# A change to a kernel

A Trainium2 kernel in Tile for eight cores. Each change is traced through the code before it is run; then its result is given, and at the end why.

## The inputs

From the reference program:

~~~python
kernel_name = 'mk_adj_resnorm_d4_adj_r2_9e31ba'
~~~

The reference program's inputs, by name, type and shape, before any split over the cores:

~~~text
x: bfloat16 [4096, 64]
adj: bfloat16 [4096, 4096]
L0_gnn_W: bfloat16 [64, 64]
L0_gnn_b: bfloat16 [64]
L1_gnn_W: bfloat16 [64, 64]
L1_gnn_att_self: bfloat16 [8, 8]
L1_gnn_att_neigh: bfloat16 [8, 8]
L1_gnn_bias: bfloat16 [8, 8]
L2_gnn_weight: bfloat16 [4, 64, 64]
~~~

## The kernel

This version passes the check below.

~~~python
from concourse import mybir, bass
BF = mybir.dt.bfloat16
F32 = mybir.dt.float32
AF = mybir.ActivationFunctionType
ALU = mybir.AluOpType
AX = mybir.AxisListType
ET = mybir.EngineType
CORES = [list(range(8))]
RCL = 1.0e13
N_ACT, N_POOL = 100, 40
EVACS = {2 * k + 1: (3 + (k + 1) // 2, (k + 1) % 2) for k in range(9)}
DMA_JT = [jt for jt in range(3, 32) if jt % 4 != 1]
FILL_AHEAD, ADD_AHEAD = 7, 4
EARLY = {jt: 1 for jt in DMA_JT if jt < 8}
BIG = 1.0e30
N_SAFE = 30.0
def input_shard_spec():
    return {"x": (("core_a", "core_b", "hbm"), None)}
def plan_units():
    plan, a_done, p_done = [], 0, 0
    for jt in range(32):
        a_want = 4 if jt < 4 or jt > 30 else 16 + (N_ACT - 20) * (jt - 3) / 27 - a_done
        n_act = max(0, min(4, round(a_want)))
        a_done += n_act
        p_want = N_POOL * min(1.0, (jt + 1.5) / 28) - p_done
        n_pool = max(0, min(4, round(p_want))) if jt < 29 else 0
        p1 = min(n_pool, 4 - n_act)
        p0 = 0 if jt in DMA_JT else n_pool - p1
        p_done += p0 + p1
        plan.append((n_act, p0, p1))
    return plan
def kernel(tc, ins, outs):
    nc = tc.nc
    x, adj, out = ins["x"], ins["adj"], outs[0]
    V, S, G, T, SP = nc.vector, nc.scalar, nc.gpsimd, nc.tensor, nc.sync
    with tc.sbuf_pool(name="big", bufs=1) as big, tc.sbuf_pool(name="small", bufs=1) as sm, \
         tc.psum_pool(name="pa", bufs=1) as psa, tc.psum_pool(name="pb", bufs=5) as psb, \
         tc.manual_schedule(engines={ET.PE, ET.DVE, ET.Activation, ET.Pool, ET.SP}):
        wf_cm = tc.sbuf_pool(name="wf", bufs=1)
        wfp = wf_cm.__enter__()
        acp_cm = tc.sbuf_pool(name="acp", bufs=1)
        acp = acp_cm.__enter__()
        S.preload_act_table_set("natural_log_exp_and_others")
        a_n = [big.tile([128, 4, 512], BF, name=f"a_n{R}") for R in range(8)]
        at = [big.tile([128, 4, 512], BF, name=f"at{R}") for R in range(8)]
        ac = [acp.tile([128, 4, 512], BF, name=f"ac{R}") for R in range(8)]
        pid = SP.partition_id()
        adjc = adj[:, bass.ds(pid * 512, 512)].rearrange("(r p t) j -> p r t j", p=128, t=4)
        adjr = adj[bass.ds(pid * 512, 512), :].rearrange("(p t) j -> p t j", t=4)
        xb0 = sm.tile([128, 4, 64], BF, name="xb0")
        S.dma_start(out=xb0[:], in_=x[:, :].rearrange("(p t) f -> p t f", t=4))
        w0 = sm.tile([64, 64], BF, name="w0")
        S.dma_start(out=w0[:], in_=ins["L0_gnn_W"][:, :])
        w1 = sm.tile([64, 80], BF, name="w1")
        S.dma_start(out=w1[:, 0:64], in_=ins["L1_gnn_W"][:, :])
        for R in range(8):
            SP.dma_start(out=ac[R][:], in_=adjc[:, R, :, :])
        for R in range(2):
            SP.dma_start(out=a_n[R][:], in_=adjr[:, :, R * 512:(R + 1) * 512])
        asn = sm.tile([64, 2], BF, name="asn")
        G.dma_start(out=asn[:, 0:1], in_=ins["L1_gnn_att_self"][:, :].rearrange("h d -> (h d)").unsqueeze(1))
        G.dma_start(out=asn[:, 1:2], in_=ins["L1_gnn_att_neigh"][:, :].rearrange("h d -> (h d)").unsqueeze(1))
        b0 = sm.tile([128, 64], BF, name="b0")
        G.dma_start(out=b0[:], in_=ins["L0_gnn_b"][:].unsqueeze(0).to_broadcast((128, 64)))
        b1 = sm.tile([1, 64], BF, name="b1")
        G.dma_start(out=b1[:], in_=ins["L1_gnn_bias"][:, :].rearrange("h d -> (h d)").unsqueeze(0))
        w2 = sm.tile([128, 4, 64], BF, name="w2")
        for half in range(2):
            G.dma_start(out=w2[64 * half:64 * half + 64, :, :], in_=ins["L2_gnn_weight"][:, :, :].rearrange("k i o -> i k o"))
        ident = sm.tile([128, 128], BF, name="ident")
        V.memset(ident[:], 1.0)
        hm = sm.tile([64, 8], F32, name="hm")
        V.memset(hm[:], 1.0)
        G.affine_select(out=ident[:], in_=ident[:], pattern=[[-1, 128]], compare_op=ALU.is_equal, fill=0.0, base=0, channel_multiplier=1)
        G.affine_select(out=hm[:], in_=hm[:], pattern=[[-8, 8]], compare_op=ALU.is_ge, fill=0.0, base=0, channel_multiplier=1)
        G.affine_select(out=hm[:], in_=hm[:], pattern=[[8, 8]], compare_op=ALU.is_ge, fill=0.0, base=7, channel_multiplier=-1)
        eps = sm.tile([128, 1], F32, name="eps")
        V.memset(eps[:], 1e-5)
        nbig = sm.tile([128, 1], F32, name="nbig")
        V.memset(nbig[:], -BIG)
        ones = sm.tile([128, 128], BF, name="ones")
        V.memset(ones[:], 1.0)
        zeros = sm.tile([128, 512], BF, name="zeros")
        V.memset(zeros[:], 0.0)
        sel = sm.tile([128, 4, 9], BF, name="sel")
        V.tensor_copy(out=sel[:], in_=ident[:].rearrange("p (q e) -> p q e", q=4)[:, :, 0:9])
        xwf = sm.tile([128, 4, 64], F32, name="xwf")
        xg = [[sm.tile([128, 8, 2, 64], BF, name=f"xg{i}{hf}") for hf in range(2)] for i in range(3)]
        xo = sm.tile([128, 8, 4, 64], BF, name="xo")
        gth = sm.tile([128, 8, 4, 8], BF, name="gth")
        gv = sm.tile([128, 8, 4, 145], BF, name="gv")
        def half(tl, hf):
            return tl[:, 2 * hf:2 * hf + 2, :]
        pools = [sm]
        def small(name, shape, dt=F32):
            return pools[-1].tile(shape, dt, name=name)
        wcount = [0]
        def warm(n):
            if n <= 0:
                return
            wcount[0] += 1
            pw = psb.tile([128, 512], F32, name="pt")
            for _ in range(n):
                T.matmul(pw[:], lhsT=ident[:], rhs=zeros[:], start=True, stop=True)
        def ln_stats(xin, st, mv):
            for t in range(4):
                V.bn_stats(out=st[:, t, :], in_=xin[:, t, :])
            for t in range(4):
                V.bn_aggr(out=mv[:, t, :], in_=st[:, t, :])
        def ln_rstd(mv, rs):
            S.activation(out=rs[:], in_=mv[:, :, 1], func=AF.Ln, bias=eps[:])
            S.activation(out=rs[:], in_=rs[:], func=AF.Exp, scale=-0.5)
        def ln_apply(xin, mean, rs, o, hf):
            for t in (2 * hf, 2 * hf + 1):
                V.tensor_scalar(out=o[:, t, :], in0=xin[:, t, :], scalar1=mean(t), scalar2=rs[:, t:t + 1], op0=ALU.subtract, op1=ALU.mult)
        shared = [gth[:], gv[:], xo[:]] + [g[:] for pair in xg for g in pair]
        with tc.collective(replica_groups=CORES, shared_outs=shared, sems=15) as cc:
            sems = list(cc.sems)
            def ag(o, i):
                s = sems.pop()
                inc = cc.remote_dma_broadcast_einops(o, i, remote_sem=s, repeat="R P T F -> S P R T F")
                cc.wait_inc(s, inc, acquire=[o])
            pwt = psa.tile([64, 64], BF, name="b0")
            T.transpose(pwt[:], w1[:, 0:64], ident[0:64, 0:64])
            wt = small("wt", [64, 64], BF)
            V.tensor_copy(out=wt[:], in_=pwt[:])
            pxt = psa.tile([64, 512], BF, name="b0")
            for t in range(4):
                T.transpose(pxt[:, t * 128:(t + 1) * 128], xb0[:, t, :], ident[:])
            xt0 = small("xt0", [64, 512], BF)
            V.tensor_copy(out=xt0[:], in_=pxt[:])
            pxw = psa.tile([128, 4, 64], F32, name="b1")
            for t in range(4):
                T.matmul(pxw[:, t, :], lhsT=xt0[:, t * 128:(t + 1) * 128], rhs=w0[:], start=True, stop=True)
            V.tensor_copy(out=xwf[:], in_=pxw[:])
            asel = small("asel", [64, 16], BF)
            V.tensor_tensor(out=asel[:, 0:8], in0=hm[:], in1=asn[:, 0:1].to_broadcast((64, 8)), op=ALU.mult)
            V.tensor_tensor(out=asel[:, 8:16], in0=hm[:], in1=asn[:, 1:2].to_broadcast((64, 8)), op=ALU.mult)
            pwa = psa.tile([64, 16], F32, name="b1")
            T.matmul(pwa[:], lhsT=wt[:], rhs=asel[:], start=True, stop=True)
            V.tensor_copy(out=w1[:, 64:80], in_=pwa[:])
            wrep = small("wrep", [64, 8, 128], BF)
            V.tensor_copy(out=wrep[:], in_=w1[:, 64:72].unsqueeze(2).to_broadcast((64, 8, 128)))
            b1x = small("b1x", [1, 4, 80], BF)
            V.memset(b1x[:], 0.0)
            V.tensor_copy(out=b1x[:, :, 0:64], in_=b1[:].unsqueeze(1).to_broadcast((1, 4, 64)))
            wc01 = small("wc01", [128, 64], BF)
            V.tensor_copy(out=wc01[0:64, :], in_=w2[0:64, 0, :])
            V.tensor_tensor(out=wc01[64:128, :], in0=w2[64:128, 1, :], in1=w2[64:128, 3, :], op=ALU.subtract)
            wc3 = small("wc3", [128, 64], BF)
            V.tensor_scalar(out=wc3[:], in0=w2[:, 3, :], scalar1=2.0, scalar2=None, op0=ALU.mult)
            pdeg = psa.tile([128, 4], F32, name="b2")
            T.matmul(pdeg[:], lhsT=ident[:], rhs=zeros[:, 0:4], start=True, stop=False, skip_group_check=True)
            for R in range(8):
                for u in range(4):
                    for t in range(4):
                        T.matmul(pdeg[:, t:t + 1], lhsT=ac[R][:, u, t::4], rhs=ones[:, 0:1], start=False, stop=R == 7 and u == 3, skip_group_check=True)
            deg = small("deg", [128, 4])
            msk = small("msk", [128, 4])
            dinv = small("dinv", [128, 4])
            zb = small("zb", [128, 4, 64], BF)
            V.tensor_scalar(out=deg[:], in0=pdeg[:], scalar1=1.0, scalar2=1e-18, op0=ALU.add, op1=ALU.max)
            V.tensor_scalar(out=msk[:], in0=pdeg[:], scalar1=-1.0, scalar2=None, op0=ALU.is_gt)
            S.activation(out=deg[:], in_=deg[:], func=AF.Ln)
            S.activation(out=deg[:], in_=deg[:], func=AF.Exp, scale=-0.5)
            V.tensor_tensor(out=xwf[:], in0=xwf[:], in1=msk[:].unsqueeze(2).to_broadcast((128, 4, 64)), op=ALU.mult)
            for hf in range(2):
                V.tensor_tensor(out=half(zb, hf), in0=half(xwf, hf), in1=deg[:, 2 * hf:2 * hf + 2].unsqueeze(2).to_broadcast((128, 2, 64)), op=ALU.mult)
                ag(xg[0][hf][:], half(zb, hf))
            V.tensor_tensor(out=dinv[:], in0=deg[:], in1=msk[:], op=ALU.mult)
            V.tensor_copy(out=a_n[2][:, 0, 0:1], in_=zb[:, 2, 0:1])
            for R in range(2, 8):
                SP.dma_start(out=a_n[R][:], in_=adjr[:, :, R * 512:(R + 1) * 512])
            def transposes(R, engs):
                for h2 in range(2):
                    pt = psb.tile([128, 2, 512], BF, name="pt")
                    for u in range(2):
                        for t in range(4):
                            T.transpose(pt[:, u, t * 128:(t + 1) * 128], a_n[R][:, t, 2 * h2 + u::4], ident[:])
                    if engs[h2] == "v":
                        V.tensor_copy(out=at[R][:, 2 * h2:2 * h2 + 2, :], in_=pt[:])
                    else:
                        S.copy(out=at[R][:, 2 * h2:2 * h2 + 2, :], in_=pt[:])
            for R in range(2):
                transposes(R, "va")
            wtiles = {}
            def new_fill(jt):
                wtiles[jt, 0] = wfp.tile([128, 4, 512], BF, name="wf", bufs=9)
                return wtiles[jt, 0]
            def minus_big(eng, jt, w, q):
                if eng is V:
                    V.tensor_scalar(out=w[:, q, :], in0=at[jt // 4][:, jt % 4, :], scalar1=1.0, scalar2=BIG, op0=ALU.subtract, op1=ALU.mult)
                else:
                    S.activation(out=w[:, q, :], in_=at[jt // 4][:, jt % 4, :], func=AF.Identity, scale=BIG, bias=nbig[:])
            for jt, by_act in EARLY.items():
                w = new_fill(jt)
                for q in range(4):
                    minus_big(S if q < by_act else V, jt, w, q)
            psum0 = [psa.tile([128, 2, 64], F32, name=f"b{1 + k}") for k in range(2)]
            for k in range(2):
                T.matmul(psum0[k][:].rearrange("p t f -> p (t f)"), lhsT=ident[:], rhs=half(zb, k).rearrange("p t f -> p (t f)"), start=True, stop=False, skip_group_check=True)
            for hf in range(2):
                for t in range(4):
                    for R in range(8):
                        for u in range(2):
                            T.matmul(psum0[t // 2][:, t % 2, :], lhsT=ac[R][:, 2 * hf + u, t::4], rhs=xg[0][hf][:, R, u, :], start=False, stop=hf == 1 and R == 7 and u == 1, skip_group_check=True)
            acp_cm.__exit__(None, None, None)
            h0 = small("h0", [128, 4, 64])
            x1b = small("x1b", [128, 4, 64], BF)
            x1f = small("x1f", [128, 4, 64])
            st0, mv0, rs0 = small("st0", [128, 4, 6]), small("mv0", [128, 4, 2]), small("rs0", [128, 4])
            def tr_half(R, h2, eng):
                pt = psb.tile([128, 2, 512], BF, name="pt")
                for u in range(2):
                    for t in range(4):
                        T.transpose(pt[:, u, t * 128:(t + 1) * 128], a_n[R][:, t, 2 * h2 + u::4], ident[:])
                (V.tensor_copy if eng == "v" else S.copy)(out=at[R][:, 2 * h2:2 * h2 + 2, :], in_=pt[:])
            for hf in range(2):
                V.tensor_tensor(out=half(h0, hf), in0=psum0[hf][:], in1=dinv[:, 2 * hf:2 * hf + 2].unsqueeze(2).to_broadcast((128, 2, 64)), op=ALU.mult)
                if hf:
                    V.bn_aggr(out=mv0[:, 0, :], in_=st0[:, 0, :])
                V.tensor_tensor(out=half(h0, hf), in0=half(h0, hf), in1=b0[:].unsqueeze(1).to_broadcast((128, 2, 64)), op=ALU.add)
                if hf:
                    V.bn_aggr(out=mv0[:, 1, :], in_=st0[:, 1, :])
                V.scalar_tensor_tensor(out=half(h0, hf), in0=half(h0, hf), scalar=0.0, in1=half(xb0, hf), op0=ALU.max, op1=ALU.add)
                for t in (2 * hf, 2 * hf + 1):
                    V.bn_stats(out=st0[:, t, :], in_=h0[:, t, :])
            for t in (2, 3):
                V.bn_aggr(out=mv0[:, t, :], in_=st0[:, t, :])
            tr_half(2, 0, "a")
            ln_rstd(mv0, rs0)
            tr_half(2, 1, "a")
            tr_half(3, 0, "a")
            acc = [psa.tile([128, 512], F32, name=("b0", "b1")[g]) for g in range(2)]
            for g in range(2):
                T.matmul(acc[g][:], lhsT=ident[:], rhs=zeros[:], start=True, stop=False, skip_group_check=True)
            po = psa.tile([128, 4, 72], F32, name="b2")
            T.matmul(po[:].rearrange("p t f -> p (t f)"), lhsT=ident[:], rhs=zeros[:, 0:288], start=True, stop=False, skip_group_check=True)
            pxt1 = psb.tile([64, 512], BF, name="pt")
            xt1 = small("xt1", [64, 512], BF)
            pf = psb.tile([128, 4, 80], F32, name="pt")
            T.matmul(pf[:].rearrange("p t f -> p (t f)"), lhsT=ones[0:1, :], rhs=b1x[:].rearrange("p t f -> p (t f)"), start=True, stop=False, skip_group_check=True)
            for hf in range(2):
                ln_apply(h0, lambda t: mv0[:, t, 0:1], rs0, x1b, hf)
                for t in (2 * hf, 2 * hf + 1):
                    T.transpose(pxt1[:, t * 128:(t + 1) * 128], x1b[:, t, :], ident[:])
            for hf in range(2):
                V.tensor_copy(out=xt1[:, 256 * hf:256 * hf + 256], in_=pxt1[:, 256 * hf:256 * hf + 256])
                for t in (2 * hf, 2 * hf + 1):
                    T.matmul(pf[:, t, :], lhsT=xt1[:, t * 128:(t + 1) * 128], rhs=w1[:], start=False, stop=True, skip_group_check=True)
            beta, rr, thf = small("beta", [128, 4, 8]), small("rr", [128, 4, 8]), small("thf", [128, 4, 8])
            payt = small("payt", [128, 4, 8], BF)
            payv = small("payv", [128, 4, 145], BF)
            ag(xo[:], x1b[:])
            S.activation(out=thf[:], in_=pf[:, :, 72:80], func=AF.Exp, scale=-0.8)
            S.activation(out=beta[:], in_=pf[:, :, 72:80], func=AF.Exp)
            S.activation(out=rr[:], in_=pf[:, :, 64:72], func=AF.Exp, scale=0.8)
            V.tensor_scalar(out=payt[:], in0=thf[:], scalar1=-1.0, scalar2=None, op0=ALU.mult)
            ag(gth[:], payt[:])
            diag = small("diag", [128, 4, 4, 128], BF)
            def make_diag(k):
                if k >= 2:
                    G.tensor_tensor(out=diag[:, :, k, :], in0=ident[:].unsqueeze(1).to_broadcast((128, 4, 128)), in1=rr[:, :, 4 + k:5 + k].to_broadcast((128, 4, 128)), op=ALU.mult)
                    return
                for t in range(4):
                    V.tensor_scalar(out=diag[:, t, k, :], in0=ident[:], scalar1=rr[:, t, 4 + k:5 + k], scalar2=None, op0=ALU.mult)
            rb = [sm.tile([128, 4, 512], BF, name=f"rb{g}") for g in range(2)]
            def rb_pe(g, q):
                pr = psb.tile([128, 512], F32, name="pt")
                T.matmul(pr[:], lhsT=wrep[:, 4 * g + q, :], rhs=xt1[:], start=True, stop=True)
                S.activation(out=rb[g][:, q, :], in_=pr[:], func=AF.Exp, scale=0.8)
            def rb_clamp(g):
                V.tensor_scalar(out=rb[g][:], in0=rb[g][:], scalar1=RCL, scalar2=1.0 / RCL, op0=ALU.min, op1=ALU.max)
            for q in range(4):
                rb_pe(0, q)
            for q in range(4):
                rb_pe(1, q)
            payV = payv[:, :, 0:72].rearrange("p t (h e) -> p t h e", e=9)
            payD = payv[:, :, 72:144].rearrange("p t (h e) -> p t h e", e=9)
            fv = pf[:, :, 0:64].rearrange("p t (h d) -> p t h d", d=8)
            V.tensor_tensor(out=payV[:, :, :, 0:8], in0=fv, in1=beta[:].unsqueeze(3).to_broadcast((128, 4, 8, 8)), op=ALU.mult)
            V.tensor_copy(out=payV[:, :, :, 8], in_=beta[:])
            V.tensor_scalar(out=rr[:], in0=rr[:], scalar1=RCL, scalar2=1.0 / RCL, op0=ALU.min, op1=ALU.max)
            make_diag(0)
            make_diag(1)
            big_n, flag = small("big_n", [128, 4, 8]), small("flag", [1, 1], mybir.dt.int32)
            flag_p = small("flag_p", [128, 1], BF)
            S.activation(out=big_n[:], in_=pf[:, :, 72:80], func=AF.Square)
            V.tensor_reduce(out=payv[:, :, 144], in_=big_n[:], axis=AX.X, op=ALU.max)
            G.tensor_tensor(out=payD, in0=payV, in1=thf[:].unsqueeze(3).to_broadcast((128, 4, 8, 9)), op=ALU.mult)
            ag(gv[:], payv[:])
            make_diag(2)
            make_diag(3)
            rb_clamp(0)
            wk_cm = tc.sbuf_pool(name="work", bufs=1)
            wk = wk_cm.__enter__()
            gthv = gth[:].rearrange("p r t h -> p (r t) h")
            def dve_ts(jt, g, qs):
                w = wtiles[jt, g]
                for q in qs:
                    src = w if g == 0 and jt in DMA_JT else rb[g]
                    V.tensor_scalar(out=w[:, q, :], in0=src[:, q, :], scalar1=gthv[:, jt, 4 * g + q:4 * g + q + 1], scalar2=0.0, op0=ALU.add, op1=ALU.max)
            def mask(jt, g, npool, n):
                w = wtiles[jt, g]
                a = at[jt // 4][:, jt % 4, :].unsqueeze(1)
                if npool:
                    G.tensor_tensor(out=w[:, 0:npool, :], in0=w[:, 0:npool, :], in1=a.to_broadcast((128, npool, 512)), op=ALU.mult)
                if n > npool:
                    V.tensor_tensor(out=w[:, npool:n, :], in0=w[:, npool:n, :], in1=a.to_broadcast((128, n - npool, 512)), op=ALU.mult)
            def act_unit(jt, k):
                pd = psb.tile([128, 512], F32, name="pt")
                for t in range(4):
                    T.matmul(pd[:, t * 128:(t + 1) * 128], lhsT=a_n[jt // 4][:, t, jt % 4::4], rhs=diag[:, t, k, :], start=True, stop=True)
                S.activation(out=wtiles[jt, 1][:, k, :], in_=pd[:], func=AF.Relu, bias=gthv[:, jt, 4 + k:5 + k])
            def final(jt, g):
                w = wtiles[jt, g]
                for q in range(4):
                    h = 4 * g + q
                    T.matmul(acc[g][32 * q:32 * q + 9, :], lhsT=gv[:, jt // 4, jt % 4, 9 * h:9 * h + 9], rhs=w[:, q, :], start=False, stop=False, skip_group_check=True, tile_position=(0, 32 * q))
            def delta(jt):
                for t in range(4):
                    T.matmul(po[:, t, :], lhsT=at[jt // 4][:, jt % 4, t * 128:(t + 1) * 128], rhs=gv[:, jt // 4, jt % 4, 72:144], start=False, stop=False, skip_group_check=True)
            def fill(jt):
                w = new_fill(jt)
                minus_big(V, jt, w, 0)
                SP.dma_start(out=w[:, 1:4, :], in_=w[:, 0:1, :].to_broadcast((128, 3, 512)))
            def add(jt):
                G.dma_start(out=wtiles[jt, 0][:], in_=rb[0][:], accum_op=ALU.add)
            def exact_attention():
                with tc.sbuf_pool(name="exact", bufs=1) as ex:
                    w1n = ex.tile([64, 8, 128], BF, name="w1n")
                    V.tensor_copy(out=w1n[:], in_=w1[:, 72:80].unsqueeze(2).to_broadcast((64, 8, 128)))
                    xat = ex.tile([64, 8, 512], BF, name="xat")
                    fj, nj = ex.tile([128, 8, 4, 8, 9], BF, name="fj"), ex.tile([128, 8, 4, 8], F32, name="nj")
                    V.memset(fj[:], 1.0)
                    bias = b1x[:].rearrange("p t f -> p (t f)")
                    def project(lhs):
                        pn = psb.tile([128, 4, 80], F32, name="pt")
                        T.matmul(pn[:].rearrange("p t f -> p (t f)"), lhsT=ones[0:1, :], rhs=bias, start=True, stop=False, skip_group_check=True)
                        for t in range(4):
                            T.matmul(pn[:, t, :], lhsT=lhs[:, t * 128:(t + 1) * 128], rhs=w1[:], start=False, stop=True, skip_group_check=True)
                        return pn
                    for R in range(8):
                        px = psb.tile([64, 512], BF, name="pt")
                        for t in range(4):
                            T.transpose(px[:, t * 128:(t + 1) * 128], xo[:, R, t, :], ident[:])
                        V.tensor_copy(out=xat[:, R, :], in_=px[:])
                        pn = project(xat[:, R, :])
                        for t in range(4):
                            V.tensor_copy(out=fj[:, R, t, :, 0:8], in_=pn[:, t, 0:64].rearrange("p (h d) -> p h d", d=8))
                        V.tensor_copy(out=nj[:, R, :, :], in_=pn[:, :, 72:80])
                    own = ex.tile([128, 4, 8], F32, name="own")
                    V.tensor_copy(out=own[:], in_=project(xt1)[:, :, 64:72])
                    mx = ex.tile([128, 4, 8, 8], F32, name="mx")
                    nrep = ex.tile([128, 8, 512], F32, name="nrep")
                    neg = ex.tile([128, 4, 512], F32, name="neg")
                    val = ex.tile([128, 512], F32, name="val")
                    for R in range(8):
                        for h in range(8):
                            pr = psb.tile([128, 512], F32, name="pt")
                            T.matmul(pr[:], lhsT=w1n[:, h, :], rhs=xat[:, R, :], start=True, stop=True)
                            S.copy(out=nrep[:, h, :], in_=pr[:])
                        V.tensor_scalar(out=neg[:].rearrange("p t (u c) -> p t u c", u=4), in0=a_n[R][:].rearrange("p t (c u) -> p t u c", u=4), scalar1=1.0, scalar2=1.0e10, op0=ALU.subtract, op1=ALU.mult)
                        for t in range(4):
                            for h in range(8):
                                V.tensor_tensor(out=val[:], in0=nrep[:, h, :], in1=neg[:, t, :], op=ALU.add)
                                V.tensor_reduce(out=mx[:, t, h, R:R + 1], in_=val[:], axis=AX.X, op=ALU.max)
                    m = ex.tile([128, 4, 8], F32, name="m")
                    V.tensor_reduce(out=m[:], in_=mx[:], axis=AX.X, op=ALU.max)
                    V.tensor_tensor(out=m[:], in0=m[:], in1=own[:], op=ALU.add)
                    V.scalar_tensor_tensor(out=m[:], in0=m[:], scalar=0.2, in1=m[:], op0=ALU.mult, op1=ALU.max)
                    srep, mrep = nrep, ex.tile([128, 8, 512], F32, name="mrep")
                    dm = ex.tile([128, 128], BF, name="dm")
                    for h in range(8):
                        pr = psb.tile([128, 512], F32, name="pt")
                        T.matmul(pr[:], lhsT=wrep[:, h, :], rhs=xt1[:], start=True, stop=True)
                        S.copy(out=srep[:, h, :], in_=pr[:])
                        pm = psb.tile([128, 512], F32, name="pt")
                        for t in range(4):
                            V.tensor_scalar(out=dm[:], in0=ident[:], scalar1=m[:, t, h:h + 1], scalar2=None, op0=ALU.mult)
                            T.matmul(pm[:, t * 128:(t + 1) * 128], lhsT=ones[:], rhs=dm[:], start=True, stop=True)
                        S.copy(out=mrep[:, h, :], in_=pm[:])
                    wx = ex.tile([128, 512], BF, name="wx")
                    T.matmul(po[:].rearrange("p t f -> p (t f)"), lhsT=ident[:], rhs=zeros[:, 0:288], start=True, stop=False, skip_group_check=True)
                    for R in range(8):
                        V.tensor_scalar(out=neg[:], in0=at[R][:], scalar1=1.0, scalar2=1.0e10, op0=ALU.subtract, op1=ALU.mult)
                        for u in range(4):
                            for h in range(8):
                                V.tensor_scalar(out=val[:], in0=srep[:, h, :], scalar1=nj[:, R, u, h:h + 1], scalar2=None, op0=ALU.add)
                                V.scalar_tensor_tensor(out=val[:], in0=val[:], scalar=0.2, in1=val[:], op0=ALU.mult, op1=ALU.max)
                                V.tensor_tensor(out=val[:], in0=val[:], in1=mrep[:, h, :], op=ALU.subtract)
                                V.tensor_tensor(out=val[:], in0=val[:], in1=neg[:, u, :], op=ALU.add)
                                S.activation(out=wx[:], in_=val[:], func=AF.Exp)
                                for t in range(4):
                                    T.matmul(po[:, t, 9 * h:9 * h + 9], lhsT=wx[:, t * 128:(t + 1) * 128], rhs=fj[:, R, u, h, :], start=False, stop=R == 7 and u == 3, skip_group_check=True)
            plan = plan_units()
            todo, ready, deltas = [], [], list(range(32))
            for jt in range(FILL_AHEAD):
                if jt in DMA_JT and jt not in EARLY:
                    fill(jt)
            for jt in range(ADD_AHEAD):
                if jt in DMA_JT:
                    add(jt)
            for jt in range(32):
                n_act, p0, p1 = plan[jt]
                if jt + ADD_AHEAD in DMA_JT:
                    add(jt + ADD_AHEAD)
                ev = None
                if jt in EVACS:
                    R, h2 = EVACS[jt]
                    ev = psb.tile([128, 2, 512], BF, name="pt")
                    for u in range(2):
                        for t in range(4):
                            T.transpose(ev[:, u, t * 128:(t + 1) * 128], a_n[R][:, t, 2 * h2 + u::4], ident[:])
                for g in range(2):
                    if (jt, g) not in wtiles:
                        wtiles[jt, g] = wk.tile([128, 4, 512], BF, name=f"w{g}", bufs=4 + 2 * g)
                for k in range(4 - n_act, 4):
                    act_unit(jt, k)
                dma = jt in DMA_JT
                new = [] if dma else [(jt, 0, p0, 4)]
                if jt + FILL_AHEAD in DMA_JT and jt + FILL_AHEAD not in EARLY:
                    fill(jt + FILL_AHEAD)
                dve_ts(jt, 0, range(4))
                if jt == 0:
                    rb_clamp(1)
                if jt == 14:
                    V.tensor_reduce(out=flag_p[:], in_=gv[:, :, :, 144], axis=AX.XY, op=ALU.max)
                    V.tensor_scalar(out=flag_p[:], in0=flag_p[:], scalar1=-1.0, scalar2=None, op0=ALU.is_gt)
                    pfl = psb.tile([1, 1], F32, name="pt")
                    T.matmul(pfl[:], lhsT=flag_p[:], rhs=ones[:, 0:1], start=True, stop=True)
                    V.tensor_scalar(out=flag[:], in0=pfl[:], scalar1=0.0, scalar2=None, op0=ALU.is_gt)
                if dma:
                    ready.append((jt, 0))
                if n_act < 4:
                    dve_ts(jt, 1, range(4 - n_act))
                    new.append((jt, 1, p1, 4 - n_act))
                else:
                    ready.append((jt, 1))
                if ev is not None:
                    V.tensor_copy(out=at[R][:, 2 * h2:2 * h2 + 2, :], in_=ev[:])
                for args in todo:
                    mask(*args)
                    ready.append(args[:2])
                todo = new
                if jt % 2 == 1:
                    while ready and ready[0][0] <= jt - (3 if jt < 31 else 2):
                        final(*ready.pop(0))
                    while deltas and deltas[0] <= (jt - 1 if jt < 27 else jt + 2):
                        delta(deltas.pop(0))
            for t in range(4):
                G.tensor_scalar(out=x1f[:, t, :], in0=h0[:, t, :], scalar1=mv0[:, t, 0:1], scalar2=rs0[:, t:t + 1], op0=ALU.subtract, op1=ALU.mult)
            for args in todo:
                mask(*args)
                ready.append(args[:2])
            for d in deltas:
                delta(d)
            for args in ready:
                final(*args)
            wk_cm.__exit__(None, None, None)
            wf_cm.__exit__(None, None, None)
            tail_cm = tc.sbuf_pool(name="tail", bufs=1)
            pools.append(tail_cm.__enter__())
            accs = [[small(f"accs{g}{hf}", [128, 256], BF) for hf in range(2)] for g in range(2)]
            h1 = small("h1", [128, 4, 64])
            x2f, x2b = small("x2f", [128, 4, 64]), small("x2b", [128, 4, 64], BF)
            st1, mv1, rs1 = small("st1", [128, 4, 6]), small("mv1", [128, 4, 2]), small("rs1", [128, 4])
            rden = small("rden", [128, 4, 8])
            for hf in range(2):
                (V.tensor_copy if hf == 0 else S.copy)(out=accs[0][hf][:], in_=acc[0][:, 256 * hf:256 * hf + 256])
            for hf in range(2):
                (V.tensor_copy if hf == 0 else S.copy)(out=accs[1][hf][:], in_=acc[1][:, 256 * hf:256 * hf + 256])
            for hf in range(2):
                for t in range(2):
                    for g in range(2):
                        T.matmul(po[:, 2 * hf + t, 36 * g:36 * g + 36], lhsT=accs[g][hf][:, t * 128:(t + 1) * 128], rhs=sel[:].rearrange("p q e -> p (q e)"), start=False, stop=True, skip_group_check=True)
            unsafe = nc.values_load(flag[0:1, 0:1], engines=[ET.PE, ET.DVE, ET.Activation, ET.Pool], min_val=0, max_val=1)
            with tc.If(unsafe > 0):
                exact_attention()
            warm(12)
            for k in range(3):
                for hf in range(2):
                    ts = slice(2 * hf, 2 * hf + 2)
                    pov = po[:, ts, :].rearrange("p t (h e) -> p t h e", e=9)
                    if k == 0:
                        V.reciprocal(out=rden[:, ts, :], in_=pov[:, :, :, 8])
                    elif k == 1:
                        V.tensor_tensor(out=half(h1, hf).rearrange("p t (h d) -> p t h d", d=8), in0=pov[:, :, :, 0:8], in1=rden[:, ts, :].unsqueeze(3).to_broadcast((128, 2, 8, 8)), op=ALU.mult)
                    else:
                        V.scalar_tensor_tensor(out=half(h1, hf), in0=half(h1, hf), scalar=0.0, in1=half(x1f, hf), op0=ALU.max, op1=ALU.add)
            ln_stats(h1, st1, mv1)
            ln_rstd(mv1, rs1)
            for hf in range(2):
                ln_apply(h1, lambda t: mv1[:, t, 0:1], rs1, x2b, hf)
                ag(xg[1][hf][:], half(x2b, hf))
            def spmm(src, names=("pt", "pt")):
                pa = [(psb if n == "pt" else psa).tile([128, 2, 64], F32, name=n) for n in names]
                for k in range(2):
                    T.matmul(pa[k][:].rearrange("p t f -> p (t f)"), lhsT=ident[:], rhs=zeros[:, 0:128], start=True, stop=False, skip_group_check=True)
                for hf in range(2):
                    for t in range(4):
                        for R in range(8):
                            for u in range(2):
                                T.matmul(pa[t // 2][:, t % 2, :], lhsT=at[R][:, 2 * hf + u, t * 128:(t + 1) * 128], rhs=src[hf][:, R, u, :], start=False, stop=hf == 1 and R == 7 and u == 1, skip_group_check=True)
                return pa
            pout = [psa.tile([128, 2, 64], F32, name=f"b{k}") for k in range(2)]
            for k in range(2):
                T.matmul(pout[k][:].rearrange("p t f -> p (t f)"), lhsT=ident[:], rhs=zeros[:, 0:128], start=True, stop=False, skip_group_check=True)
            for hf in range(2):
                ln_apply(h1, lambda t: mv1[:, t, 0:1], rs1, x2f, hf)
            c01 = small("c01", [128, 4, 128], BF)
            V.tensor_copy(out=c01[:, :, 0:64], in_=x2b[:])
            pa = spmm(xg[1])
            t1b = small("t1b", [128, 4, 64], BF)
            for hf in range(2):
                V.tensor_copy(out=half(t1b, hf), in_=pa[hf][:])
                ag(xg[2][hf][:], half(t1b, hf))
            V.tensor_copy(out=c01[:, :, 64:128], in_=t1b[:])
            pc = psb.tile([128, 512], BF, name="pt")
            for t in range(4):
                T.transpose(pc[:, t * 128:(t + 1) * 128], c01[:, t, :], ident[:])
            c01t = small("c01t", [128, 512], BF)
            S.copy(out=c01t[:], in_=pc[:])
            pa = spmm(xg[2])
            t2b = small("t2b", [128, 4, 64], BF)
            for hf in range(2):
                V.scalar_tensor_tensor(out=half(t2b, hf), in0=pa[hf][:], scalar=2.0, in1=half(x2f, hf), op0=ALU.mult, op1=ALU.subtract)
                ag(xg[0][hf][:], half(t2b, hf))
            for t in range(4):
                T.matmul(pout[t // 2][:, t % 2, :], lhsT=c01t[:, t * 128:(t + 1) * 128], rhs=wc01[:], start=False, stop=False, skip_group_check=True)
            pc2 = psb.tile([64, 512], BF, name="pt")
            for t in range(4):
                T.transpose(pc2[:, t * 128:(t + 1) * 128], t2b[:, t, :], ident[:])
            t2t = small("t2t", [64, 512], BF)
            S.copy(out=t2t[:], in_=pc2[:])
            for t in range(4):
                T.matmul(pout[t // 2][:, t % 2, :], lhsT=t2t[:, t * 128:(t + 1) * 128], rhs=w2[0:64, 2, :], start=False, stop=False, skip_group_check=True)
            pT = [psb.tile([128, 256], F32, name="pt") for k in range(2)]
            for hf in range(2):
                for k in range(2):
                    for R in range(8):
                        for u in range(2):
                            T.matmul(pT[k][64 * u:64 * u + 64, :], lhsT=xg[0][hf][:, R, u, :], rhs=at[R][:, 2 * hf + u, 256 * k:256 * k + 256], start=hf == 0 and R == 0, stop=hf == 1 and R == 7)
            t3t = [small(f"t3t{k}", [128, 256], BF) for k in range(2)]
            V.tensor_copy(out=t3t[0][:], in_=pT[0][:])
            S.copy(out=t3t[1][:], in_=pT[1][:])
            for t in range(4):
                T.matmul(pout[t // 2][:, t % 2, :], lhsT=t3t[t // 2][:, (t % 2) * 128:(t % 2 + 1) * 128], rhs=wc3[:], start=False, stop=True, skip_group_check=True)
            warm(14)
            h2, x3f, x3b = small("h2", [128, 4, 64]), small("x3f", [128, 4, 64]), small("x3b", [128, 4, 64], BF)
            st2, mv2, rs2 = small("st2", [128, 4, 6]), small("mv2", [128, 4, 2]), small("rs2", [128, 4])
            for hf in range(2):
                V.tensor_tensor(out=half(h2, hf), in0=pout[hf][:], in1=half(x2f, hf), op=ALU.add)
                for t in (2 * hf, 2 * hf + 1):
                    V.bn_stats(out=st2[:, t, :], in_=h2[:, t, :])
                for t in (2 * hf, 2 * hf + 1):
                    V.bn_aggr(out=mv2[:, t, :], in_=st2[:, t, :])
            ln_rstd(mv2, rs2)
            for hf in range(2):
                ln_apply(h2, lambda t: mv2[:, t, 0:1], rs2, x3b, hf)
                ag(xg[1][hf][:], half(x3b, hf))
            for hf in range(2):
                ln_apply(h2, lambda t: mv2[:, t, 0:1], rs2, x3f, hf)
            y = small("y", [128, 4, 64])
            V.tensor_scalar(out=y[:], in0=x3f[:], scalar1=0.9, scalar2=1.0, op0=ALU.mult, op1=ALU.add)
            st3, mv3, rs3 = small("st3", [128, 4, 6]), small("mv3", [128, 4, 2]), small("rs3", [128, 4])
            ln_stats(y, st3, mv3)
            ln_rstd(mv3, rs3)
            pa = spmm(xg[1])
            pr = small("pr", [128, 4, 64])
            outer, mean = small("outer", [128, 4]), small("mean", [128, 4])
            ob = small("ob", [128, 4, 64], BF)
            for hf in range(2):
                ts = slice(2 * hf, 2 * hf + 2)
                for t in (2 * hf, 2 * hf + 1):
                    V.tensor_tensor_reduce(out=pr[:, t, :], in0=pa[hf][:, t % 2, :], in1=x3f[:, t, :], scale=1.0, scalar=0.0, op0=ALU.mult, op1=ALU.add, accum_out=outer[:, t:t + 1])
                V.scalar_tensor_tensor(out=mean[:, ts], in0=outer[:, ts], scalar=-0.01, in1=mv3[:, ts, 0], op0=ALU.mult, op1=ALU.add)
                V.scalar_tensor_tensor(out=mean[:, ts], in0=outer[:, ts], scalar=0.01, in1=mean[:, ts], op0=ALU.mult, op1=ALU.add)
                ln_apply(y, lambda t: mean[:, t:t + 1], rs3, ob, hf)
                ag(xo[:, :, ts, :], half(ob, hf))
        SP.dma_start(out=out[:, :].rearrange("(r p t) f -> p r (t f)", p=128, t=4), in_=xo[:].rearrange("p r t f -> p r (t f)"))
        tail_cm.__exit__(None, None, None)
~~~

## The check

Each version is built for the chip and then run in the instruction-level simulator with its race detector on. The run must end, and the outputs must be finite and agree with the reference within bounds. A version can fail by a data race, a semaphore race, a deadlock, NaN or inf, wrong values, a read of memory that it has not written, or a refusal by the build. The simulator fills memory that was never written with NaN and refuses most reads of bytes that still belong to an earlier tile. Tile gives a tile its slot at its first write; tiles of one tag take their slots in the order in which the code first writes them, while other ready work may be reordered; a deadlock over slots is found when the kernel is built.

## Change 1, to the kernel above

~~~diff
--- before.py
+++ after.py
@@ -426,7 +426,7 @@
                     rb_clamp(1)
                 if jt == 14:
                     V.tensor_reduce(out=flag_p[:], in_=gv[:, :, :, 144], axis=AX.XY, op=ALU.max)
-                    V.tensor_scalar(out=flag_p[:], in0=flag_p[:], scalar1=-1.0, scalar2=None, op0=ALU.is_gt)
+                    V.tensor_scalar(out=flag_p[:], in0=flag_p[:], scalar1=N_SAFE * N_SAFE, scalar2=None, op0=ALU.is_gt)
                     pfl = psb.tile([1, 1], F32, name="pt")
                     T.matmul(pfl[:], lhsT=flag_p[:], rhs=ones[:, 0:1], start=True, stop=True)
                     V.tensor_scalar(out=flag[:], in0=pfl[:], scalar1=0.0, scalar2=None, op0=ALU.is_gt)
@@ -510,6 +510,8 @@
                 ln_apply(h1, lambda t: mv1[:, t, 0:1], rs1, x2f, hf)
             c01 = small("c01", [128, 4, 128], BF)
             V.tensor_copy(out=c01[:, :, 0:64], in_=x2b[:])
+            x1_seen = small("x1_seen", [128, 1], BF)
+            G.tensor_copy(out=x1_seen[:], in_=xo[:, 7, 3, 63:64])
             pa = spmm(xg[1])
             t1b = small("t1b", [128, 4, 64], BF)
             for hf in range(2):
~~~

### Trace

1. The diff, hunk by hunk.
 - Hunk 1 alters the threshold at `jt == 14`: `flag_p` is compared with `N_SAFE * N_SAFE` = 900.0 instead of -1.0. It touches `flag_p` [128,1] BF, then `pfl`, `flag`, and the `tc.If` that reads `flag`.
 - Hunk 2 adds `x1_seen` [128,1] BF in the tail pool and a Pool `tensor_copy` from `xo[:, 7, 3, 63:64]`. It touches `xo` and its gather semaphore.

2. What the threshold decides. `big_n` is a square, so its maximum exceeded -1 in every partition. The column sum was then 128, `flag` was 1, and `exact_attention()` always ran. Its first matmul on `po` has `start=True`, so the fast path's sums were discarded. With 900, the branch runs only if some neighbour logit exceeds 30 in size. `gv` is gathered, so all cores see the same values and agree on the branch. With ordinary layer-normed inputs the likely value is 0, and `po` then keeps the fast path. Hidden faults there would now show, so it needs tracing.

3. Is the algebra right? The weight is exp(leaky(s+n)) = exp(0.2s)·exp(n)·max(exp(0.8s), exp(-0.8n)). The factor exp(0.2s) cancels in the normalisation. With r and th as the two arguments, max = relu(r-th)+th. `payt` is -th, `beta` is exp(n), `payV` is beta·[f,1], and `payD` is `payV` times th. `final` sums relu(r-th)·payV and `delta` sums adj·payD. At |n| = 30, beta is about 1e13 and th about 2.6e10, both finite in bf16. The algebra closes.

4. Is the mask applied in each route?
 - jt=0: `n_act` is 4, so `act_unit` forms adj·r and relu adds -th; adj=0 gives 0. Group 0 is not in `DMA_JT`, so it goes through `todo` and `mask`.
 - jt=3: the early fill gives 0 or -1e30, `add(3)` adds the clamped `rb[0]`, and `dve_ts` adds -th with a floor of 0. Masked entries become 0.
 - jt=14: group 0 was filled at trip 7 from `at[3]` half 1, which was evacuated at trip 1. Group 1 takes 4-n_act heads through `mask` and the rest from ACT.
 - jt=31: leftovers in `ready` are drained after the loop.
 No contribution is lost.

5. Do indices agree? `at[R][:, u, t*128+p]` has source node 512R+4p+u on partitions and destination 4p+t on columns. `gv[:, R, u, :]` names the same source, and `xt1` has the same column order. `acc` rows are 32q..32q+8, with the other rows zeroed by the initial matmul. `sel` picks 32q+e, giving 36 columns per group, and the two groups fill 72. `V.reciprocal` reads e=8, the beta sum. The `sel` matmuls add onto `po` because its columns were already written; the Trainium skill's PSUM page says a matmul without the first flag accumulates where the bit is set. The values agree up to bf16 rounding.

6. With the branch skipped, who consumes the x1 gather? The x1 data in `xo` was read only by the PE transposes inside the branch. Could the final `ag(xo[:, :, ts, :], ...)` then meet the first gather's writes? The new Pool copy reads `xo` outside the branch. `cc.wait_inc(s, inc, acquire=[o])` attaches the wait to readers of that tile, so Pool waits for the whole increment.

7. Is that read ordered before another core's last write? The copy stands before `ag(xg[2])` and `ag(xg[0])`, and each core's final output needs data from those later gathers by every core. The order is direct if those broadcasts follow the copy on Pool; the printed lines do not show which engine issues them. That is the remaining doubt, along with whether the wait is kept after the `If`. Placement between the gathers fits the first reading.

8. Legality. Both `x1_seen` operands are [128,1] bf16 in SBUF, and the Trainium skill allows a GpSimd copy there while forbidding only PSUM. `xo` has sizes 8, 4, 64, so index 7, 3, 63 is its last element. `flag_p` is written by the reduce before the compare, and 900 is an fp32 immediate. Two bytes in tail, after `work` and `wf` are closed, are negligible. The semaphore count is unchanged.

9. Weighing. No certain fault was met. The riskiest new access is the Pool read of `xo`, closed by its acquire wait and its place before `ag(xg[2])`. The forecast is a pass, with a residual chance of a race on `xo`.

Verdict before the run: it passes the check (chance of passing: 80 in 100).

### Result

The version failed with a data race.

~~~text
concourse.bass_interp.WorkerRaceCondition: Worker process crashed during simulation: 1 (exit code 1), 3 (exit code 1), 4 (exit code 1), 6 (exit code 1)
Worker 1 raised bass_rust.RaceCondition: Multi-core race on xo_191: prior op issued by core 0, current op issued by core 7 (detected on core 0)
WRITE(xo_191) without proper synchronization with prior op READ(xo_191) which is core 0 Pool instruction #76, but this WRITE is only synchronized with core 0 Pool instructions through #75.
Prior Instruction I-5504 :  PL TensorCopy wait:S[collective_12_88]>=16 out=[dt.bfloat16@x1_seen_5503_set:[[1, 128], [1, 1]]] in=[dt.bfloat16@xo_191_set+2047:[[2048, 128], [1, 1]]]  update:S[Pool_88]++1 layer=timed_kernel
Current Instruction I-6090 :  PL RemoteDMABroadcastHostgenTriggerAnt wait:S[Pool_88]>=43 out=[dt.bfloat16@xo_191_set+128:[[2048, 128], [256, 8], [1, 128]]] in=[dt.bfloat16@ob_6075_set+128:[[256, 128], [1, 128]]] contiguous_bytes=256 remote_sem=101 remote_sem_name=collective_0_88 local_sem_update=SyncUpdate(sync_type='semaphore', id=139, ant_name='DMAHOSTGEN3_88', update_mode='sem-add-imm', update_value=16, update_reg=None) src_stride_d=0 src_stride_i=262144 src_stride_j=0 dst_stride_s=512 dst_stride_i=262144 dst_stride_j=0 dim_i=128 dim_j=1 dst_shared=False cce=0 cce_dtype=0 replica_group_size [cut]
Prior Instruction Traceback:
File "kernel.py", line 514, in kernel
G.tensor_copy(out=x1_seen[:], in_=xo[:, 7, 3, 63:64])
Current Instruction Traceback:
File "kernel.py", line 582, in kernel
ag(xo[:, :, ts, :], half(ob, hf))
File "kernel.py", line 121, in ag
inc = cc.remote_dma_broadcast_einops(o, i, remote_sem=s, repeat="R P T F -> S P R T F")
~~~

## Trying a fix

Core 0's Pool copy I-5504 (#76) reads `xo`; core 7's final send I-6090 writes it, ordered only after core 0's Pool #75. Its wait `S[Pool_88]>=43` is on core 7 and says nothing about core 0's copy. The message is cut after `replica_group_size`. Change 1's `G.tensor_copy` set this off: later `ag(xg[2]...)` triggers also issue on Pool, but issue order is not completion, and their source `t1b` comes from Vector. The copy's completion therefore likely reaches no peer. A repair can make that read complete before a send which every core consumes. Vector fits: it later writes `t1b`, and the send must wait for those writes, whose counted completion follows the read. No other early reader of `xo` runs outside the branch.

~~~diff
--- before.py
+++ after.py
@@ -512,5 +512,5 @@
             V.tensor_copy(out=c01[:, :, 0:64], in_=x2b[:])
             x1_seen = small("x1_seen", [128, 1], BF)
-            G.tensor_copy(out=x1_seen[:], in_=xo[:, 7, 3, 63:64])
+            V.tensor_copy(out=x1_seen[:], in_=xo[:, 7, 3, 63:64])
             pa = spmm(xg[1])
             t1b = small("t1b", [128, 4, 64], BF)
~~~

Vector waits for the x1 gather, reads `xo`, then writes `t1b`; the `xg[2]` sends wait for those writes, and all peers consume `xg[2]` before their final sends. This orders both the read and the first gather's writes. No tile, semaphore or cycle is added. The remaining risks are a detector that wants a tie more direct than Vector's counted order, and a value fault in the now exposed fast path. Both look smaller than the closed fault. Chance of passing: 88 in 100.

The patched version passed the check.

The run confirms that with the read on Vector the check reports neither this race nor wrong values; the patched version was not run on a chip. The patch cures the fault: sends that peers must receive now wait for Vector work behind the read. The same read placed before Vector's writes of `t2b` should also serve. No run tested the threshold hunk alone.

## Why change 1 failed

A read of a buffer that peers will overwrite must have finished before its core makes a send that the remote writer has to receive first, directly or through another core's send. The rule comes from the pushed writes: the writer learns of this core only through what this core sends. In the first kernel the branch always ran, and its PE transposes of `xo` led through `po` and `h1` into every later send.

The racing write comes three gather rounds after a copy of one element per partition, with Pool dispatching those later sends behind it. On a chip the read would very likely be long over; the checker objects because nothing orders it.

The trace in hindsight. Step 7 asked the right question, whether the read is ordered before another core's last write, then let it go: "The order is direct if those broadcasts follow the copy on Pool". It took place in one engine's queue for completion. The Trainium skill's GPSIMD page says completion gates what waits on an instruction's semaphore and does not hold back the next Pool instruction. The printed code gave the test: no later line reads `x1_seen`, and `half(t1b, hf)`, `half(t2b, hf)` and `half(x3b, hf)` come from Vector, so no source of those sends depended on the copy. In the patched version the read stands in the queue of the engine that writes them. Step 9 had called the read closed by "its place before `ag(xg[2])`".

Step 6's wait is real, and the message prints it as `S[collective_12_88]>=16`; it orders the read after the first gather, not before the last. Step 6 also rightly saw that skipping the branch takes its `xo` reads away.

To carry over. When a read is added to order a buffer's reuse by remote writes, check that a send which the remote writer must receive before it writes waits for that read's completion, through its engine's count or its result; a place earlier in the Pool queue did not count here.
